# Rescheduling of the last layer's tail: a hand-laid stage order with logits and exponentials separated, expert outputs turned back through the `rowsum` bank, and the first scores shown earlier

A Trainium2 kernel in raw Bass, reviewed for correctness before it was run.

## The reference

~~~python
import numpy as np
import jax
import jax.numpy as jnp
def _softmax(x, axis=-1):
    return jax.nn.softmax(x, axis=axis)
def _gelu(x):
    return jax.nn.gelu(x, approximate=True)
def _silu(x):
    return jax.nn.silu(x)
def _sigmoid(x):
    return jax.nn.sigmoid(x)
def _layernorm(x, axis=-1, eps=1e-05):
    m = jnp.mean(x, axis=axis, keepdims=True)
    v = jnp.var(x, axis=axis, keepdims=True)
    return (x - m) / jnp.sqrt(v + eps)
def _scatter_add(tgt, idx, src, axis=0):
    return tgt.at[idx].add(src)
def _segment_sum(src, seg, n):
    return jax.ops.segment_sum(src, seg, n)
kernel_name = 'mk_adj_ffn_d2_adj_r2_734776'
def setup_inputs(seed: int=0):
    np.random.seed(seed)
    _w = jnp.asarray
    def _rec_inputs():
        import jax
        import jax.numpy as jnp
        _gk = jax.random.key(seed)
        x = -0.000929 + 1 * jax.random.normal(jax.random.fold_in(_gk, 1), (2048, 128), jnp.float32)
        _a = jax.random.bernoulli(jax.random.fold_in(_gk, 2), 0.00195312, (2048, 2048))
        _a = jnp.logical_or(_a, jnp.eye(2048, dtype=bool))
        _af = _a.astype(jnp.float32)
        adj = _af
        return (x, adj)
    x, adj = _rec_inputs()
    def _L0_gnn_setup():
        import jax, jax.numpy as jnp
        import numpy as np
        ALPHA = 0.2
        NEG_INF = -9000000000000000.0
        LN_EPS = 1e-05
        N = 2048
        IN_F = 128
        OUT_F = 128
        HEADS = 4
        HEAD_DIM = OUT_F // HEADS
        EDGE_PROB = 0.02
        key = jax.random.key(seed)
        kx, ka, kw, kav = jax.random.split(key, 4)
        x = jax.random.normal(kx, (N, IN_F), dtype=jnp.float32)
        adj = jax.random.bernoulli(ka, EDGE_PROB, (N, N)).astype(jnp.float32)
        adj = jnp.maximum(adj, jnp.eye(N, dtype=jnp.float32))
        def xavier(k, shape, gain=1.414):
            fan_in, fan_out = (shape[0], shape[1])
            bound = gain * np.sqrt(6.0 / (fan_in + fan_out))
            return jax.random.uniform(k, shape, jnp.float32, -bound, bound)
        W = xavier(kw, (IN_F, OUT_F))
        a = xavier(kav, (2 * HEAD_DIM, 1))
        gamma = jnp.ones((OUT_F,), dtype=jnp.float32)
        beta = jnp.zeros((OUT_F,), dtype=jnp.float32)
        return {'x': x, 'adj': adj, 'W': W, 'a': a, 'gamma': gamma, 'beta': beta}
    _L0_gnn_all = _L0_gnn_setup()
    _L0_gnn_in = {k: v for k, v in _L0_gnn_all.items() if k in ('W', 'a', 'gamma', 'beta')}
    del _L0_gnn_all
    def _L0_ffn_setup():
        import jax, jax.numpy as jnp
        import numpy as np
        DIM = 128
        HEADS = 8
        NUM_KEYS = 128
        NUM_KV = NUM_KEYS ** 2
        PK_TOPK = 16
        FINAL_TOPK = 16
        DIM_KEY = DIM // 2
        P = 2
        def _pk(x, Wq_pk, pk_keys):
            b, n, _ = x.shape
            q = (x @ Wq_pk).reshape(b, n, P, HEADS, DIM_KEY).transpose(2, 0, 1, 3, 4)
            sim = jnp.einsum('pbnhd,pkhd->pbnhk', q, pk_keys)
            scores, idx = jax.lax.top_k(sim, PK_TOPK)
            idx0 = idx[0]
            idx1 = idx[1] * NUM_KEYS
            index = (idx0[..., :, None] + idx1[..., None, :]).reshape(b, n, HEADS, PK_TOPK * PK_TOPK)
            score = (scores[0][..., :, None] + scores[1][..., None, :]).reshape(b, n, HEADS, PK_TOPK * PK_TOPK)
            final_scores, pk_idx = jax.lax.top_k(score, FINAL_TOPK)
            final_indices = jnp.take_along_axis(index, pk_idx, axis=-1)
            final_scores = jax.nn.softmax(final_scores, axis=-1)
            return (final_scores, final_indices)
        key = jax.random.key(seed)
        ks = jax.random.split(key, 7)
        b, n = (2, 512)
        std = 0.02
        x = jax.random.normal(ks[0], (b, n, DIM), dtype=jnp.float32)
        Wq_pk = jax.random.normal(ks[1], (DIM, P * HEADS * DIM_KEY), dtype=jnp.float32) * std
        pk_keys = jax.random.normal(ks[2], (P, NUM_KEYS, HEADS, DIM_KEY), dtype=jnp.float32) * std
        Wq = jax.random.normal(ks[3], (DIM, HEADS * DIM), dtype=jnp.float32) * std
        keys_table = jax.random.normal(ks[4], (NUM_KV * HEADS, DIM), dtype=jnp.float32) * std
        values_table = jax.random.normal(ks[5], (NUM_KV * HEADS, DIM), dtype=jnp.float32) * std
        Wo = jax.random.normal(ks[6], (DIM * HEADS, DIM), dtype=jnp.float32) * std
        return {'x': x, 'Wq_pk': Wq_pk, 'pk_keys': pk_keys, 'Wq': Wq, 'keys_table': keys_table, 'values_table': values_table, 'Wo': Wo}
    _L0_ffn_all = _L0_ffn_setup()
    _L0_ffn_in = {k: v for k, v in _L0_ffn_all.items() if k in ('Wq_pk', 'pk_keys', 'Wq', 'keys_table', 'values_table', 'Wo')}
    del _L0_ffn_all
    def _L1_gnn_setup():
        import jax, jax.numpy as jnp
        import numpy as np
        N = 4096
        D = 128
        DENSITY = 0.02
        key = jax.random.key(seed)
        k1, k2, k3, k4 = jax.random.split(key, 4)
        inputs = jax.random.normal(k1, (N, D), dtype=jnp.float32)
        vals = jax.random.uniform(k2, (N, N), dtype=jnp.float32, minval=0.1, maxval=1.0)
        mask = jax.random.uniform(k3, (N, N), dtype=jnp.float32) < DENSITY
        adj = jnp.where(mask, vals, 0.0)
        H_v = 0.1 * jax.random.normal(k4, (D, 1), dtype=jnp.float32)
        return {'inputs': inputs, 'adj': adj, 'H_v': H_v}
    _L1_gnn_all = _L1_gnn_setup()
    _L1_gnn_in = {k: v for k, v in _L1_gnn_all.items() if k in ('H_v',)}
    del _L1_gnn_all
    def _L1_ffn_setup():
        import jax, jax.numpy as jnp
        import numpy as np
        B, K, D = (256, 16, 128)
        E = 32
        H = int(D * 0.25)
        key = jax.random.key(seed)
        ks = jax.random.split(key, 7)
        d_rs = D ** (-0.5)
        h_rs = H ** (-0.5)
        x = jax.random.normal(ks[0], (B, K, D), dtype=jnp.float32)
        router_w = jax.random.uniform(ks[1], (E, D), jnp.float32, -d_rs, d_rs)
        router_b = jax.random.uniform(ks[2], (E,), jnp.float32, -d_rs, d_rs)
        W1 = jax.random.uniform(ks[3], (E, D, H), jnp.float32, -h_rs, h_rs)
        b1 = jax.random.uniform(ks[4], (E, H), jnp.float32, -h_rs, h_rs)
        W2 = jax.random.uniform(ks[5], (E, H, D), jnp.float32, -d_rs, d_rs)
        b2 = jax.random.uniform(ks[6], (E, D), jnp.float32, -d_rs, d_rs)
        return {'x': x, 'router_w': router_w, 'router_b': router_b, 'W1': W1, 'b1': b1, 'W2': W2, 'b2': b2}
    _L1_ffn_all = _L1_ffn_setup()
    _L1_ffn_in = {k: v for k, v in _L1_ffn_all.items() if k in ('router_w', 'router_b', 'W1', 'b1', 'W2', 'b2')}
    del _L1_ffn_all
    return {'x': x, 'adj': adj, 'L0_gnn_W': _L0_gnn_in['W'], 'L0_gnn_a': _L0_gnn_in['a'], 'L0_gnn_gamma': _L0_gnn_in['gamma'], 'L0_gnn_beta': _L0_gnn_in['beta'], 'L0_ffn_Wq_pk': _L0_ffn_in['Wq_pk'], 'L0_ffn_pk_keys': _L0_ffn_in['pk_keys'], 'L0_ffn_Wq': _L0_ffn_in['Wq'], 'L0_ffn_keys_table': _L0_ffn_in['keys_table'], 'L0_ffn_values_table': _L0_ffn_in['values_table'], 'L0_ffn_Wo': _L0_ffn_in['Wo'], 'L1_gnn_H_v': _L1_gnn_in['H_v'], 'L1_ffn_router_w': _L1_ffn_in['router_w'], 'L1_ffn_router_b': _L1_ffn_in['router_b'], 'L1_ffn_W1': _L1_ffn_in['W1'], 'L1_ffn_b1': _L1_ffn_in['b1'], 'L1_ffn_W2': _L1_ffn_in['W2'], 'L1_ffn_b2': _L1_ffn_in['b2']}
def reference(x, adj, L0_gnn_W, L0_gnn_a, L0_gnn_gamma, L0_gnn_beta, L0_ffn_Wq_pk, L0_ffn_pk_keys, L0_ffn_Wq, L0_ffn_keys_table, L0_ffn_values_table, L0_ffn_Wo, L1_gnn_H_v, L1_ffn_router_w, L1_ffn_router_b, L1_ffn_W1, L1_ffn_b1, L1_ffn_W2, L1_ffn_b2):
    import jax
    import jax.numpy as jnp
    def _L0_gnn_ref(x, adj, W, a, gamma, beta):
        import jax, jax.numpy as jnp
        import numpy as np
        ALPHA = 0.2
        NEG_INF = -9000000000000000.0
        LN_EPS = 1e-05
        N = 2048
        IN_F = 128
        OUT_F = 128
        HEADS = 4
        HEAD_DIM = OUT_F // HEADS
        EDGE_PROB = 0.02
        n = x.shape[0]
        head_dim = a.shape[0] // 2
        heads = W.shape[1] // head_dim
        h = (x @ W).reshape(n, heads, head_dim)
        src = jnp.einsum('nhd,d->nh', h, a[:head_dim, 0])
        dst = jnp.einsum('nhd,d->nh', h, a[head_dim:, 0])
        e = src[:, :, None] + dst.T[None, :, :]
        e = jnp.where(e > 0, e, ALPHA * e)
        mask = adj[:, None, :] > 0
        e = jnp.where(mask, e, NEG_INF)
        attn = jax.nn.softmax(e, axis=-1)
        out = jnp.einsum('nhm,mhd->nhd', attn, h)
        out = out.reshape(n, heads * head_dim)
        mu = jnp.mean(out, axis=-1, keepdims=True)
        var = jnp.var(out, axis=-1, keepdims=True)
        out = (out - mu) / jnp.sqrt(var + LN_EPS) * gamma + beta
        return out
    def _L0_ffn_ref(x, Wq_pk, pk_keys, Wq, keys_table, values_table, Wo):
        import jax, jax.numpy as jnp
        import numpy as np
        DIM = 128
        HEADS = 8
        NUM_KEYS = 128
        NUM_KV = NUM_KEYS ** 2
        PK_TOPK = 16
        FINAL_TOPK = 16
        DIM_KEY = DIM // 2
        P = 2
        def _pk(x, Wq_pk, pk_keys):
            b, n, _ = x.shape
            q = (x @ Wq_pk).reshape(b, n, P, HEADS, DIM_KEY).transpose(2, 0, 1, 3, 4)
            sim = jnp.einsum('pbnhd,pkhd->pbnhk', q, pk_keys)
            scores, idx = jax.lax.top_k(sim, PK_TOPK)
            idx0 = idx[0]
            idx1 = idx[1] * NUM_KEYS
            index = (idx0[..., :, None] + idx1[..., None, :]).reshape(b, n, HEADS, PK_TOPK * PK_TOPK)
            score = (scores[0][..., :, None] + scores[1][..., None, :]).reshape(b, n, HEADS, PK_TOPK * PK_TOPK)
            final_scores, pk_idx = jax.lax.top_k(score, FINAL_TOPK)
            final_indices = jnp.take_along_axis(index, pk_idx, axis=-1)
            final_scores = jax.nn.softmax(final_scores, axis=-1)
            return (final_scores, final_indices)
        b, n, d = x.shape
        q = (x @ Wq).reshape(b, n, HEADS, DIM) * DIM ** (-0.5)
        kv_scores, indices = _pk(x, Wq_pk, pk_keys)
        offsets = jnp.arange(HEADS, dtype=indices.dtype) * NUM_KV
        ind = indices + offsets[None, None, :, None]
        k = jnp.einsum('bnhk,bnhkd->bnhd', kv_scores, keys_table[ind])
        v = jnp.einsum('bnhk,bnhkd->bnhd', kv_scores, values_table[ind])
        sim = jnp.einsum('bihd,bjhd->bhij', q, k)
        neg = -jnp.finfo(sim.dtype).max
        causal = jnp.tril(jnp.ones((n, n), dtype=bool))
        sim = jnp.where(causal, sim, neg)
        attn = jax.nn.softmax(sim, axis=-1)
        out = jnp.einsum('bhij,bjhd->bhid', attn, v)
        out = out.transpose(0, 2, 1, 3).reshape(b, n, HEADS * DIM)
        return out @ Wo
    def _L1_gnn_ref(inputs, adj, H_v):
        import jax, jax.numpy as jnp
        import numpy as np
        N = 4096
        D = 128
        DENSITY = 0.02
        scores = jnp.squeeze(inputs @ H_v, -1)
        mask = adj != 0.0
        logits = adj * scores[None, :]
        neg = jnp.asarray(jnp.finfo(logits.dtype).min, logits.dtype)
        logits = jnp.where(mask, logits, neg)
        m = jnp.max(logits, axis=1, keepdims=True)
        e = jnp.where(mask, jnp.exp(logits - m), 0.0)
        s = jnp.sum(e, axis=1, keepdims=True)
        weights = e / jnp.where(s > 0, s, 1.0)
        return weights @ inputs
    def _L1_ffn_ref(x, router_w, router_b, W1, b1, W2, b2):
        import jax, jax.numpy as jnp
        import numpy as np
        B, K, D = (256, 16, 128)
        E = 32
        H = int(D * 0.25)
        xf = x.reshape(-1, D)
        logits = xf @ router_w.T + router_b
        idx = jnp.argmax(logits, axis=-1)
        w1t = jnp.take(W1, idx, axis=0)
        h = jnp.einsum('nd,ndh->nh', xf, w1t) + jnp.take(b1, idx, axis=0)
        h = jax.nn.relu(h)
        w2t = jnp.take(W2, idx, axis=0)
        out = jnp.einsum('nh,nhd->nd', h, w2t) + jnp.take(b2, idx, axis=0)
        out = jax.nn.relu(out)
        return out.reshape(x.shape)
    x = x + _L0_gnn_ref(_layernorm(x, axis=-1), adj, L0_gnn_W, L0_gnn_a, L0_gnn_gamma, L0_gnn_beta)
    x = x + _L0_ffn_ref(_layernorm(x, axis=-1)[None], L0_ffn_Wq_pk, L0_ffn_pk_keys, L0_ffn_Wq, L0_ffn_keys_table, L0_ffn_values_table, L0_ffn_Wo)[0]
    x = x + _L1_gnn_ref(_layernorm(x, axis=-1), adj, L1_gnn_H_v)
    x = x + _L1_ffn_ref(_layernorm(x, axis=-1)[None], L1_ffn_router_w, L1_ffn_router_b, L1_ffn_W1, L1_ffn_b1, L1_ffn_W2, L1_ffn_b2)[0]
    return x
_drawn_inputs = setup_inputs
def setup_inputs(seed=0):
    import zlib
    import numpy as np
    out = dict(_drawn_inputs(seed))
    spreads = {'L0_gnn_gamma': (1.0, 0.2), 'L0_gnn_beta': (0.0, 0.1)}
    factors = {'L0_ffn_Wq_pk': 22.838,
     'L0_ffn_pk_keys': 8.0,
     'L0_ffn_Wq': 64.0,
     'L0_ffn_keys_table': 64.0,
     'L0_ffn_values_table': 8.0,
     'L0_ffn_Wo': 8.0,
     'L1_ffn_b1': 7.545,
     'L1_ffn_b2': 3.025}
    for name, (base, spread) in spreads.items():
        noise = np.random.default_rng([zlib.crc32(name.encode()), seed]).standard_normal(out[name].shape)
        drawn = base * np.exp(spread * noise) if base else spread * noise
        out[name] = jnp.asarray(drawn.astype(out[name].dtype))
    for name, factor in factors.items():
        out[name] = (out[name] * factor).astype(out[name].dtype)
    return out
~~~

## The kernel before

This version passed the check below.

Parts that the change does not touch are left out, as marked.

~~~python
from contextlib import ExitStack
import concourse.bass as bass
from concourse import mybir
from concourse.alu_op_type import AluOpType as ALU
F32 = mybir.dt.float32
BF16 = mybir.dt.bfloat16
U32 = mybir.dt.uint32
I32 = mybir.dt.int32
ACT = mybir.ActivationFunctionType
AX = mybir.AxisListType.X
P = 128
EPS = 1e-5
HIDE = -1e30
def chunk_widths(blocks):
    return [4] * (blocks // 4) + ([blocks % 4] if blocks % 4 else [])
def plan_steps(tiles):
    items, pending, count = [], [], dict(pair=0, kept=0, heads=0, met=0)
    def add(kind, fetch, turn_at, **what):
        item = dict(kind=kind, fetch=[], turn={}, kept=count["kept"], heads=count["heads"], met=count["met"], **what)
        for place, wanted in enumerate(fetch):
            if place in turn_at:
                item["turn"][place] = list(pending)
# ... lines 23 to 68 left out
def build_network(nc, x, adj, W, WT, a, gamma, beta, WqpkT, pkT, Wq, kv_table, Wo, Hv,
                  router_wT, router_b, W1, b1, W2, b2, out):
    N = x.shape[0]
    T = N // P
    GH, GD = 4, 32
    H, K = 8, 16
    E = router_wT.shape[1]
    EC = W1.shape[1] // P
    KEYS_PER_HEAD = kv_table.shape[0] // H
    ROW = kv_table.shape[1]
    STEPS = 4
    HW = P + 2 * GH
    SLOTS = 4
    GROUPS = H
    SLOPE = 0.2
    CH = N // 512
# ... lines 85 to 94 left out
    x1_dram = nc.dram_tensor("x1_dram", [N, P], F32, kind="Internal").ap()
    x2_dram = nc.dram_tensor("x2_dram", [N, P], F32, kind="Internal").ap()
    v_dram = nc.dram_tensor("v_dram", [N, H * P], F32, kind="Internal").ap()
    with ExitStack() as ctx:
        def sb(name, shape, dt=F32):
            return ctx.enter_context(nc.sbuf_tensor(name, shape, dt))
        def sem(name):
            return ctx.enter_context(nc.semaphore(name))
# ... lines 103 to 105 left out
        TILE_KV = 2 * H * P
# ... lines 107 to 123 left out
        WB = 544
# ... lines 125 to 205 left out
        score_part = [kv[:, 8 + a, 1024:1536].rearrange("p (t n) -> p t n", n=P) for a in range(4)]
        score_b = mix_keys[:, :]
        mix_T = sums_sb[:, :, :].rearrange("p b n -> p (b n)")
        y_T = kv[:, T - 1, 0:512]
        hid = [ring_flat[:, c * 512:(c + 1) * 512] for c in range(EC)]
        w1_sb = att_p[:, 0:E * 32]
# ... lines 212 to 216 left out
        sel_expert = dst3[0:E, 0:EC * P].rearrange("p (c n) -> p c n", c=EC)
        x3 = [o_sb[:, 4 * b:4 * b + 4, :] for b in range(2)]
        y_moe = [pt_sb[:, b, :].rearrange("p (j n) -> p j n", j=4) for b in range(2)]
        x2_in = [w_block[:, b * 512:(b + 1) * 512].rearrange("p (j n) -> p j n", j=4) for b in range(2)]
        xn3T = qT[:, 0:4, :]
# ... lines 222 to 226 left out
        rtop = best[:, :, :, :].rearrange("p a b k -> p (a b k)")[:, 0:32].rearrange("p (j k) -> p j k", j=4)
        rpos = place[:, :, :, :].rearrange("p a b k -> p (a b k)")[:, 0:32].rearrange("p (j k) -> p j k", j=4)
        rposf = placef[:, :, :, :].rearrange("p a b k -> p (a b k)")[:, 0:32].rearrange("p (j k) -> p j k", j=4)
        wide = ctx.enter_context(nc.psum_tensor("wide", [P, 2048], F32))
        turn = [ctx.enter_context(nc.psum_tensor(f"turn{i}", [P, 512], F32)) for i in range(2)]
        rowsum = ctx.enter_context(nc.psum_tensor("rowsum", [P, 512], F32))
        acc = ctx.enter_context(nc.psum_tensor("acc", [P, 512], F32))
        turnb = [t[:, :].bitcast(BF16) for t in turn]
        (c_mem, c_x, c_w, c_pk, c_ab, c_ablock, c_adj, c_ident, c_wa_in, c_wa, c_wa_sb, c_mix, c_mix_sb, c_xn, c_xT,
         c_xT_sb, c_h, c_sd, c_h_sb, c_sd_sb, c_d3, c_d3_sb, c_hide, c_pool) = [
            sem("start_" + n) for n in
            "mem x w pk ab ablock adj ident wa_in wa wa_sb mix mix_sb xn xT xT_sb h sd h_sb sd_sb d3 d3_sb hide pool".split()]
        dst_shown, dst_used, gat_bent, gat_logit, gat_exp, gat_turned, gat_copied, gat_summed, gat_out = [
            sem("gat_" + n) for n in "shown used bent logit exp turned copied summed out".split()]
        sims_made, sims_in, picks_done, top_ready, top_exp = [
            sem("pick_" + n) for n in "made in done top exp".split()]
# ... lines 243 to 248 left out
            sem("att_" + n) for n in "wqin qmade qin smade smax p turned copied omade oin".split()]
        own_s, own_max, own_p, own_turned, own_pt, own_o, own_on, own_oturned, own_ot, wo_in, y_made = [
            sem("own_" + n) for n in "s max p turned pt o on oturned ot woin ymade".split()]
        xt_in, adj_in, hide_ready, x1_made, x1_out, xn1_made, xn1T_made, xn1T_in, x1_back, x2_made, x2_out = [
            sem("mid_" + n) for n in "xt adj hide x1 x1out xn1 xn1T xn1Tin x1back x2 x2out".split()]
        hv_in, t_w, t_sel = [sem("last_" + n) for n in "hv w sel".split()]
        t_x2 = [sem(f"last_x2_{b}") for b in range(2)]
        t_out = [sem(f"last_out{b}") for b in range(2)]
        adj_row_in = [sem(f"last_adj{i}") for i in range(6)]
        score_rows, score_shown, score_in, mix_logit, mix_exp, mix_turned, mix_copied, mix_summed, mix_taken, \
            mix_back, x3_made = [sem("mix_" + n) for n in
            "rows shown in logit exp turned copied summed taken back x3".split()]
        xn3_made, xn3T_made, xn3T_in, route_made, route_hot, hot_turned, hot_in, hid_made, hid_relu, \
            moe_made, moe_relu, moe_back, moe_out = [sem("moe_" + n) for n in
            "xn3 xn3T xn3Tin route hot turned in hid relu made relu2 back out".split()]
        def token(j):
            return 4 * (j % 4) + j // 4
        def plan_last():
            order = []
            for i in range(T + 1):
                u, place = i // 4 - 1, i % 4
                if i < T:
                    order.append(("L", i))
                if u >= 0 and place == 2:
                    order.append(("B", u))
                if u >= 0 and place == 3:
                    order.append(("C", u))
                if u >= 1 and place == 0 and i < T:
                    order.append(("H", u - 1))
                if u >= 1 and place == 1:
                    order += [("Y", u - 1), ("Z", u - 1)]
                if i > 0:
                    order.append(("T", i - 1))
                if u >= 0 and place == 0:
                    order.append(("A", u))
            last = T // 4 - 1
            return order + [("H", last - 1), ("Y", last - 1), ("B", last), ("Z", last - 1), ("C", last), ("H", last),
                            ("Y", last), ("Z", last)]
        last_order = plan_last()
        FIRST = 4
        def logits_done(i):
            return max(1, i - FIRST + 2)
        def load_row(eng, i):
            eng.dma_start(adj_row[i % 6], adj[i * P:(i + 1) * P, :].rearrange("p (c n) -> p c n", c=CH))\
               .then_inc(adj_row_in[i % 6], 16)
        def tail_sync(sp):
            sp.wait_ge(codes_turned, T)
            sp.dma_start(rw_sb, router_wT).then_inc(t_w, 16)
            sp.dma_start(rb_sb, router_b.partition_broadcast(P)).then_inc(t_w, 16)
            sp.wait_ge(xn1T_made, T)
            sp.dma_start(b2_sb, b2).then_inc(t_w, 16)
            sp.wait_ge(y_made, T)
            sp.dma_start(w1_sb, W1).then_inc(t_w, 16)
            sp.dma_start(w2_sb, W2.rearrange("(c p) n -> p c n", p=P)).then_inc(t_w, 16)
            sp.wait_ge(score_shown, 2)
            load_row(sp, 5)
            sp.wait_ge(x2_out, 16 * T)
# ... lines 306 to 309 left out
            def store(u):
                sp.wait_ge(moe_out, u + 1)
                sp.dma_start(out.rearrange("(t p) d -> p t d", p=P)[:, 4 * u:4 * u + 4, :], y_moe[u % 2])\
                  .then_inc(t_out[u % 2], 16)
            load_x2(0)
            load_x2(1)
            for stage, i in last_order:
                if stage == "T" and i + 6 < T:
                    sp.wait_ge(mix_turned, CH * (i + 1))
                    load_row(sp, i + 6)
                if stage == "B" and i + 2 < T // 4:
                    load_x2(i + 2)
                if stage == "Z":
                    store(i)
            for b in range(2):
                sp.wait_ge(t_out[b], 16 * (T // 8))
        def tail_pool(pool):
            pool.wait_ge(picks_done, STEPS * T)
            pool.memset(sel_expert, 0.0)
            pool.memset(far_off[:, :], -HIDE).then_inc(c_pool, 1)
            pool.wait_ge(c_pool, 4)
            pool.affine_select(out=sel_expert.rearrange("e c (q n) -> e c q n", q=4),
                               in_=sel_expert.rearrange("e c (q n) -> e c q n", q=4),
                               compare_op=ALU.not_equal, fill=-1.0, base=0,
                               pattern=[[-4, EC], [-1, 4], [0, 32]], channel_multiplier=1).then_inc(t_sel, 1)
        def tail_tensor(pe, show_scores):
            show_scores(T - 4, T, 2)
            pe.wait_ge(score_in, 2)
            def turn_row(i):
                pe.wait_ge(mix_exp, i + 1)
                for c in range(CH):
                    after(pe, mix_copied, CH * i + c - 1)
                    for b in range(4):
                        mm = pe.transpose(turn[c % 2][:, b * P:(b + 1) * P], adj_row[i % 6][:, c, b * P:(b + 1) * P], ident[:, :])
                    mm.then_inc(mix_turned, 1)
            def sum_rows(u):
                pe.wait_ge(mix_copied, 4 * CH * (u + 1))
                for b in range(T):
                    mm = pe.matmul(acc[:, :], xn1T[:, b, :], weights_T[u % 2][b // 4][:, b % 4, :],
                                   start=(b == 0), stop=(b == T - 1))
                mm.then_inc(mix_summed, 1)
                pe.wait_ge(mix_taken, u + 1)
                after(pe, x3_made, u)
                for j in range(4):
                    mm = pe.transpose(rowsum[:, j * P:(j + 1) * P], mix_T[:, j * P:(j + 1) * P], ident[:, :])
                mm.then_inc(mix_back, 1)
            def route(u):
                pe.wait_ge(t_w, 16 * 5)
                pe.wait_ge(xn3_made, u + 1)
                after(pe, moe_relu, u)
                for j in range(4):
                    mm = pe.transpose(wide[:, 1024 + j * P:1024 + (j + 1) * P], xn3[:, j, :], ident[:, :])
                mm.then_inc(xn3T_made, 1)
                pe.wait_ge(xn3T_in, u + 1)
                after(pe, moe_out, u)
                for j in range(4):
                    mm = pe.matmul(wide[:, 1536 + j * E:1536 + (j + 1) * E], xn3T[:, j, :], rw_sb, start=True, stop=True)
                mm.then_inc(route_made, 1)
            def expert(u):
                pe.wait_ge(route_hot, u + 1)
                for j in range(4):
                    mm = pe.transpose(wide[0:E, 1024 + j * P:1024 + (j + 1) * P], onehot[:, j, :], ident[:, :])
                mm.then_inc(hot_turned, 1)
            def hidden(u):
                pe.wait_ge(hot_in, u + 1)
                pe.wait_ge(t_sel, 1)
                for c in range(EC):
                    after(pe, hid_relu, EC * u + c - 1)
                    bank = wide[:, (c % 2) * 512:(c % 2 + 1) * 512]
                    pe.matmul(bank, w1_sb[:, c * P:(c + 1) * P], xn3T.rearrange("p j n -> p (j n)"), start=True, stop=False)
                    pe.matmul(bank, sel_expert[:, c, :], onehotTb, start=False, stop=True).then_inc(hid_made, 1)
            def output(u):
                pe.matmul(wide[:, 1024:1536], b2_sb, onehotT, start=True, stop=False)
                for c in range(EC):
                    pe.wait_ge(hid_relu, EC * u + c + 1)
                    mm = pe.matmul(wide[:, 1024:1536], w2_sb[:, c, :], hid[c], start=False, stop=(c == EC - 1))
                mm.then_inc(moe_made, 1)
                pe.wait_ge(moe_relu, u + 1)
                for j in range(4):
                    mm = pe.transpose(wide[:, 1536 + j * P:1536 + (j + 1) * P], y_T[:, j * P:(j + 1) * P], ident[:, :])
                mm.then_inc(moe_back, 1)
            for stage, i in last_order:
                if stage == "T":
                    turn_row(i)
                elif stage == "A":
                    sum_rows(i)
                elif stage == "B":
                    route(i)
                elif stage == "C":
                    expert(i)
                elif stage == "H":
                    hidden(i)
                elif stage == "Y":
                    output(i)
        def tail_scalar(act):
            act.wait_ge(score_shown, 2)
            act.activation(score_b[:, 1536:2048], wide[:, 1536:2048], ACT.Copy).then_inc(score_in, 1)
            def four(bank):
                return bank.rearrange("p (j n) -> p j n", j=4)
            for stage, i in last_order:
                if stage == "L":
                    act.wait_ge(mix_logit, logits_done(i))
                    act.activation(adj_row[i % 6], adj_row[i % 6], ACT.Exp, bias=mix_nm[:, i:i + 1],
                                   accum_out=mix_sum[:, i:i + 1]).then_inc(mix_exp, 1)
                elif stage == "T":
                    u, j = i // 4, i % 4
                    after(act, mix_summed, u - 1)
                    for c in range(CH):
                        act.wait_ge(mix_turned, CH * i + c + 1)
                        act.activation(weights_T[u % 2][c][:, :, j * P:(j + 1) * P], four(turn[c % 2][:, :]), ACT.Copy)\
                           .then_inc(mix_copied, 1)
                elif stage == "A":
                    act.wait_ge(mix_summed, i + 1)
                    after(act, mix_back, i)
                    act.activation(mix_T, acc[:, :], ACT.Copy).then_inc(mix_taken, 1)
                elif stage == "B":
                    act.wait_ge(xn3T_made, i + 1)
                    act.activation(xn3T, four(wide[:, 1024:1536]), ACT.Copy).then_inc(xn3T_in, 1)
                elif stage == "C":
                    act.wait_ge(hot_turned, i + 1)
                    act.wait_ge(t_sel, 1)
                    act.activation(onehotTb, wide[0:E, 1024:1536], ACT.Relu, bias=far_off[:, 0:1], scale=HIDE)
                    act.activation(onehotT, wide[0:E, 1024:1536], ACT.Copy).then_inc(hot_in, 1)
                elif stage == "H":
                    after(act, moe_made, i)
                    for c in range(EC):
                        act.wait_ge(hid_made, EC * i + c + 1)
                        act.activation(hid[c], wide[:, (c % 2) * 512:(c % 2 + 1) * 512], ACT.Relu,
                                       bias=b1_sb[:, c:c + 1]).then_inc(hid_relu, 1)
                elif stage == "Y":
                    act.wait_ge(moe_made, i + 1)
                    after(act, moe_back, i)
                    act.activation(y_T, wide[:, 1024:1536], ACT.Relu).then_inc(moe_relu, 1)
        def tail_vector(dve, inverse_root, norm_tiles, part_scores):
            norm_tiles(T - 1, T, x1[:, :].rearrange("p (t n) -> p t n", t=1))
            part_scores(3, 3, 4).then_inc(score_rows, 1)
            dve.wait_ge(score_in, 2)
            def first_logits():
                for i in range(FIRST):
                    dve.tensor_tensor(adj_row[i][:, 3, :], adj_row[i][:, 3, :], score_b[:, 1536:2048], ALU.mult)
                dve.drain()
                for i in range(FIRST):
                    dve.tensor_tensor_reduce(adj_row[i][:, 3, :], adj_row[i][:, 3, :], first_hide[i][:, 1536:2048], 1.0, -3e38,
                                             ALU.add, ALU.max, mix_m[:, i:i + 1])
                dve.drain()
                dve.tensor_tensor(mix_m[:, 0:FIRST], mix_m[:, 0:FIRST], far_m[:, :], ALU.max)
                dve.drain()
                dve.tensor_scalar(mix_nm[:, 0:FIRST], mix_m[:, 0:FIRST], -1.0, None, ALU.mult).then_inc(mix_logit, 1)
            def logits(i):
                row = adj_row[i % 6]
                dve.wait_ge(adj_row_in[i % 6], 16 * (i // 6 + 1))
                dve.tensor_scalar(row_hide[i % 3].rearrange("p (c n) -> p c n", c=CH), row, 0.0, HIDE, ALU.is_equal, ALU.mult)
                dve.drain()
                dve.tensor_tensor(row, row, score_b.rearrange("p (c n) -> p c n", c=CH), ALU.mult)
                dve.drain()
                dve.tensor_tensor_reduce(row, row, row_hide[i % 3].rearrange("p (c n) -> p c n", c=CH), 1.0, -3e38,
# ... lines 466 to 468 left out
            def residual(u):
# ... lines 470 to 478 left out
                for j in range(4):
                    last = dve.scalar_tensor_tensor(x3[u % 2][:, j, :], rowsum[:, j * P:(j + 1) * P],
                                                    mix_r[:, 4 * u + j:4 * u + j + 1], x2_in[u % 2][:, j, :], ALU.mult, ALU.add)
                last.then_inc(x3_made, 1)
                dve.drain()
                for j in range(4):
                    dve.bn_stats(stats[:, j, :], x3[u % 2][:, j, :])
                dve.drain()
                for j in range(4):
# ... lines 488 to 490 left out
                for j in range(4):
                    last = dve.tensor_scalar(xn3[:, j, :], x3[u % 2][:, j, :], moments[:, j, 0:1], y[:, j:j + 1],
                                             ALU.subtract, ALU.mult)
                last.then_inc(xn3_made, 1)
            def expert(u):
                dve.wait_ge(route_made, u + 1)
                dve.tensor_tensor(rlog, wide[:, 1536:1536 + 4 * E].rearrange("p (j e) -> p j e", j=4),
                                  rb_sb.rearrange("p (o e) -> p o e", o=1).to_broadcast([P, 4, E]), ALU.add)
                dve.drain()
                for j in range(4):
                    dve.max(rtop[:, j, :], rlog[:, j, :])
                dve.drain()
                for j in range(4):
                    dve.max_index(rpos[:, j, :], rtop[:, j, :], rlog[:, j, :])
                dve.drain()
                dve.tensor_copy(rposf, rpos)
                dve.drain()
                dve.tensor_tensor(onehot, iota32[:, :].rearrange("p (o e) -> p o e", o=1).to_broadcast([P, 4, E]),
                                  rposf[:, :, 0:1].to_broadcast([P, 4, E]), ALU.is_equal).then_inc(route_hot, 1)
            first_logits()
            for stage, i in last_order:
                if stage == "L" and i >= FIRST:
                    logits(i)
                elif stage == "B":
                    residual(i)
                elif stage == "C":
                    expert(i)
                elif stage == "Z":
                    dve.wait_ge(moe_back, i + 1)
                    after(dve, t_out[i % 2], 16 * (i // 2))
                    dve.tensor_tensor(y_moe[i % 2], wide[:, 1536:2048].rearrange("p (j n) -> p j n", j=4), x3[i % 2],
                                      ALU.add).then_inc(moe_out, 1)
        block = ctx.enter_context(nc.Block())
        @block.sync
        def _(sp):
            xr = x.rearrange("(t p) d -> p t d", p=P)
            sp.dma_start(x_all, xr).then_inc(c_x, 16)
            sp.dma_start(wt_sb[:, :], WT).then_inc(c_wa_in, 16)
            for q in range(4):
                sp.dma_start(a_col[32 * q:32 * q + 32, :], a).then_inc(c_ab, 16)
            sp.dma_start(gat_w[:, 0:P], W).then_inc(c_w, 16)
            sp.dma_start(wqpkT_sb, WqpkT).then_inc(c_pk, 16)
            sp.dma_start(pkT_sb, pkT).then_inc(c_pk, 16)
            sp.dma_start(masked_dst, adj[0:P, :]).then_inc(c_adj, 16)
            sp.dma_start(gamma_b[:, :], gamma.partition_broadcast(P)).then_inc(c_mem, 16)
            sp.dma_start(beta_b[:, :], beta.partition_broadcast(P)).then_inc(c_mem, 16)
            sp.dma_start(b1_sb[:, :], b1).then_inc(c_mem, 16)
            sp.dma_start(wq_pair[:, :], Wq[:, 0:2 * P]).then_inc(wq_in, 16)
            sp.wait_ge(c_h, 1)
            sp.dma_start(adj_next, adj[P:2 * P, :]).then_inc(adj_in, 16)
            def store_values(pair):
                if pair % 2 == 1:
                    G = pair // 2
# ... lines 544 to 553 left out
            def own_loads(it):
# ... lines 555 to 564 left out
                sp.wait_ge(x2_made, d + 1)
                sp.dma_start(x2_dram[d * P:(d + 1) * P, :], xn1T[:, d, :] if d < T - 1 else x1[:, :]).then_inc(x2_out, 16)
            def store_all(it):
                for pair in it["fetch"]:
# ... lines 569 to 580 left out
            for it in plan:
# ... lines 582 to 586 left out
                if it["kind"] == "step":
                    if it["q"] == T - 1 and it["s"] == 0:
                        sp.wait_ge(x1_made, T)
                        sp.dma_start(hv_b, Hv.rearrange("d o -> (d o)").partition_broadcast(P)).then_inc(hv_in, 16)
                    if it["g"] is not None and it["g"] % STEPS == 0:
                        load_xt(it["g"] // STEPS)
                    if it["q"] is not None and STEPS * it["q"] + it["s"] + 1 < STEPS * T:
# ... lines 594 to 605 left out
        def _(pool):
# ... lines 607 to 631 left out
            pool.iota(iota_i[:, :], [[1, P]], base=0, channel_multiplier=0)
            pool.tensor_copy(identb[:, :], ident[:, :]).then_inc(c_pool, 1)
            pool.wait_ge(c_pool, 3)
            pool.affine_select(out=sel_head[:, :, :], in_=sel_head[:, :, :], compare_op=ALU.not_equal, fill=1.0,
# ... lines 636 to 651 left out
        def _(pe):
# ... lines 653 to 682 left out
            def sum_pair(pair):
                G = pair // 2
# ... lines 685 to 697 left out
            def turn_groups(groups):
                for G in groups:
                    pe.wait_ge(rows_copied, G + 1)
                    after(pe, rows_out, G)
                    pe.transpose(turn[1][:, 0:P], sums_sb[:, G % 2, 0:P], ident[:, :]).then_inc(rows_turned, 1)
            def fetch(pair):
                if pair is not None:
# ... lines 705 to 720 left out
            def own_keys(it):
# ... lines 722 to 724 left out
                if d == T - 1:
                    pe.wait_ge(score_in, 1)
                for h in range(H):
                    mm = pe.matmul(wide[:, h * P:(h + 1) * P], qT[:, h, :], kv[:, d, h * P:(h + 1) * P],
# ... lines 729 to 789 left out
            def step(it):
                m, p, q, s = it["g"], it["k"], it["q"], it["s"]
                pairs, turns, kept = it["fetch"], it["turn"], it["kept"]
                main = q is not None and q > 0
                after(pe, xn1T_in, it["heads"] // STEPS)
                if q is not None:
# ... lines 796 to 810 left out
                if main:
# ... lines 812 to 817 left out
                    def values_of(h):
                        return turn_and_sum(att_p, widths, p_turned, p_copied, chunks_before(q, h),
                                            lambda b: kv[:, b, (H + h) * P:(H + h + 1) * P],
                                            acc[:, (h % 2) * P:(h % 2 + 1) * P])
# ... lines 822 to 844 left out
                if it["ahead"] is not None:
                    show_head(it["ahead"])
            def show_scores(lo, hi, count):
                pe.wait_ge(score_rows, count)
                for t in range(lo, hi):
                    mm = pe.matmul(wide[:, t * P:(t + 1) * P], score_part[t // 4][:, t % 4, :], ident[:, :],
                                   start=True, stop=True)
                mm.then_inc(score_shown, 1)
            def turn_xn1(g):
                pe.wait_ge(xn1_made, g + 1)
                pe.transpose(turn[0][:, 0:P], xn_tmp[:, :], ident[:, :]).then_inc(xn1T_made, 1)
            def end(it):
                g, k = it["g"], it["k"]
                if k is not None:
                    pe.wait_ge(codes_ready, k + 1)
                    after(pe, rows_out, it["kept"])
                    pe.transpose(turn[1][:, 0:P], w_tile[:, :], ident[:, :])
                    pe.transpose(turn[1][:, P:2 * P], code_tile[:, :], ident[:, :]).then_inc(codes_turned, 1)
                fetch(it["fetch"][0])
                if k is not None:
                    pe.wait_ge(idx_ready, k + 1)
                turn_groups(it["turn"][1])
                fetch(it["fetch"][1])
                if it["last"]:
                    show_scores(0, T - 4, 1)
                fetch(it["fetch"][2])
                if it["ahead"] is not None:
                    show_head(it["ahead"])
                if g is not None:
                    turn_xn1(g)
            for it in plan:
                if it["kind"] == "graph":
                    graph(it)
                elif it["kind"] == "step":
                    step(it)
                elif it["kind"] == "end":
                    end(it)
                else:
                    own_keys(it)
            tail_tensor(pe, show_scores)
        @block.scalar
        def _(act):
            act.wait_ge(c_mix, 1)
            for i, bank in enumerate((turn[0], turn[1], rowsum, acc)):
                last = act.activation(mix_keys[:, i * 512:(i + 1) * 512], bank[:, :], ACT.Copy)
            last.then_inc(c_mix_sb, 1)
            act.wait_ge(c_xT, 1)
            act.activation(xnT_all, wide[:, 0:N], ACT.Copy).then_inc(c_xT_sb, 1)
            act.wait_ge(c_sd, 1)
            for i in range(2):
                tiles = 3 - 2 * i
                act.activation(h_all[:, (12 + 3 * i) * P:(12 + 3 * i + tiles) * P].rearrange("p (t n) -> p t n", n=P),
                               turn[i][:, 0:tiles * HW].rearrange("p (t c) -> p t c", c=HW)[:, :, 0:P], ACT.Copy)
            for b in range(4):
                last = act.activation(h_all[:, 3 * b * P:(3 * b + 3) * P].rearrange("p (t n) -> p t n", n=P),
                                      wide[:, b * 512:b * 512 + 3 * HW].rearrange("p (t c) -> p t c", c=HW)[:, :, 0:P],
                                      ACT.Copy)
            last.then_inc(c_h_sb, 1)
            act.wait_ge(c_d3, 1)
            for i in range(T // 8):
                last = act.activation(dst3[:, i * 1024:(i + 1) * 1024], turnb[i][0:96, :], ACT.Copy)
            last.then_inc(c_d3_sb, 1)
            def copy_chunks(widths, turned, copied, count, between=None):
                for q, w in enumerate(widths):
                    if q == 2 and between:
                        between()
                    act.wait_ge(turned, count + q + 1)
                    act.activation(pt_sb[:, q % 2, 0:w * P], turn[q % 2][:, 0:w * P], ACT.Copy).then_inc(copied, 1)
            def copy_group(G):
                act.wait_ge(rows_used, 4 * (G + 1))
                after(act, v_out[G % 2], 16 * (G // 2))
                after(act, rows_turned, G - 1)
                act.activation(sums_sb[:, G % 2, :], rowsum[:, 0:ROW], ACT.Copy)\
                   .then_inc(rows_copied, 1)
            def keep_groups(groups):
                for G in groups:
# ... lines 921 to 924 left out
                    act.activation(kv[:, r, 0:H * P].rearrange("p (h t) -> p t h", h=H)[:, 16 * q:16 * q + 16, :],
                                   turn[1][:, 0:P].rearrange("p (u h) -> p u h", h=H), ACT.Copy).then_inc(rows_out, 1)
            def fetch(pair):
                if pair is not None and pair % 2 == 1:
                    copy_group(pair // 2)
            def own_keys(it):
# ... lines 931 to 980 left out
            def step(it):
                m, p, q, s = it["g"], it["k"], it["q"], it["s"]
                pairs, turns = it["fetch"], it["turn"]
                main = q is not None and q > 0
                if q == T - 1 and s >= 2:
                    act.wait_ge(o_made, met(q, 4) // 2)
                    load_row(act, 2 * s - 4)
                    load_row(act, 2 * s - 3)
                if q is not None:
                    n = STEPS * q + s
                    act.wait_ge(q_made, n + 1)
                    act.activation(qT[:, 2 * s:2 * s + 2, :], turn[0][:, 0:2 * P].rearrange("p (e n) -> p e n", e=2),
                                   ACT.Copy, scale=float(P) ** -0.5).then_inc(q_in, 1)
                if p is not None:
                    act.wait_ge(sims_made, p + 1)
                    after(act, picks_done, p)
                    act.activation(sims[:, :, :], turn[1][:, :].rearrange("p (c n) -> p c n", c=4), ACT.Copy)\
                       .then_inc(sims_in, 1)
                fetch(pairs[0])
# ... lines 1000 to 1003 left out
                def exps(h):
# ... lines 1005 to 1007 left out
                    act.activation(att_p[:, 0:q * P], wide[:, 0:q * P], ACT.Exp, bias=att_nm[:, h:h + 1],
                                   accum_out=att_sum[:, h:h + 1]).then_inc(p_made, 1)
                if main and m is None:
                    exps(2 * s)
                if m is not None:
                    copy_chunks([4] * CH, gat_turned, gat_copied, m * CH, (lambda: exps(2 * s)) if main else None)
                if p is not None:
                    act.wait_ge(top_ready, p + 1)
# ... lines 1016 to 1020 left out
                    exps(2 * s + 1)
                    copy_chunks(chunk_widths(q), p_turned, p_copied, chunks_before(q, 2 * s + 1))
                bend_ahead(it)
            def bend_ahead(it):
                if it["ahead"] is not None:
                    bend(it["ahead"], att_p[:, 0:N])
            def take_xn1(g):
                act.wait_ge(xn1T_made, g + 1)
                act.activation(xn1T[:, g, :], turn[0][:, 0:P], ACT.Copy).then_inc(xn1T_in, 1)
            def end(it):
                g, k = it["g"], it["k"]
                if k is not None:
                    act.wait_ge(codes_turned, k + 1)
                    after(act, rows_used, 4 * GROUPS * (k - 1))
                    act.activation(wT[:, k % 2, :], turn[1][:, 0:P], ACT.Copy)
                    act.activation(idxT[:, k % 2, :], turn[1][:, P:2 * P], ACT.Copy).then_inc(idx_ready, 1)
                if it["last"]:
                    load_row(act, 4)
                fetch(it["fetch"][0])
                keep_groups(it["turn"][1])
                fetch(it["fetch"][1])
                if it["last"]:
                    act.wait_ge(score_shown, 1)
                    act.activation(score_b[:, 0:1536], wide[:, 0:1536], ACT.Copy).then_inc(score_in, 1)
                fetch(it["fetch"][2])
                bend_ahead(it)
                if g is not None:
                    take_xn1(g)
            for it in plan:
                if it["kind"] == "graph":
                    graph(it)
                elif it["kind"] == "step":
                    step(it)
                elif it["kind"] == "end":
                    end(it)
                else:
                    own_keys(it)
            tail_scalar(act)
        @block.vector
        def _(dve):
            def inverse_root(var, n):
                v, y, q, z = (rs[:, i, 0:n] for i in range(4))
# ... lines 1063 to 1068 left out
                for _ in range(3):
# ... lines 1070 to 1074 left out
                    dve.drain()
                return y
            def norm(dst, src):
                dve.bn_stats(stats[:, 0, :], src)
# ... lines 1079 to 1081 left out
                y = inverse_root(moments[:, 0, 1:2], 1)
                return dve.tensor_scalar(dst, src, moments[:, 0, 0:1], y, ALU.subtract, ALU.mult)
            dve.memset(dst_nat[:, 0:768], 0.0)
            dve.memset(dst_nat2[:, 0:768], 0.0)
# ... lines 1086 to 1370 left out
            def far_logits():
                take_sums()
                dve.wait_ge(score_in, 1)
                for i in range(FIRST):
                    dve.wait_ge(adj_row_in[i], 16)
# ... lines 1376 to 1431 left out
def kernel(x, adj, L0_gnn_W, L0_gnn_a, L0_gnn_gamma, L0_gnn_beta, L0_ffn_Wq_pk, L0_ffn_pk_keys, L0_ffn_Wq,
# ... lines 1433 to 1437 left out
    D = L0_ffn_Wq_pk.shape[0]
# ... lines 1439 to 1456 left out
    for name, v in arrays.items():
        in_maps[f"in_{name}"] = v
        args.append(nc.dram_tensor(f"in_{name}", v.shape, mybir.dt.from_np(v.dtype), kind="ExternalInput").ap())
    args.append(nc.dram_tensor("out_0", x.shape, F32, kind="ExternalOutput").ap())
# ... lines 1461 to 1464 left out
~~~

## The change

The tail's `plan_last` becomes an explicit order in which the vector engine's logits ("L") and the scalar engine's exponentials ("E") are separate stages, so each engine can run ahead and the expert work fills the gaps. The expert output's transposes move from the fourth bank of `wide` to `rowsum`. The `route` stage then no longer has its own wait for the previous group's output, and the last group can be routed before the group before it is finished. The score broadcast in the last `end` item is also moved ahead of the fetches, so the first logits can start earlier.

~~~diff
--- before.py
+++ after.py
@@ -263,28 +263,21 @@
             "xn3 xn3T xn3Tin route hot turned in hid relu made relu2 back out".split()]
         def token(j):
             return 4 * (j % 4) + j // 4
         def plan_last():
-            order = []
-            for i in range(T + 1):
-                u, place = i // 4 - 1, i % 4
-                if i < T:
-                    order.append(("L", i))
-                if u >= 0 and place == 2:
-                    order.append(("B", u))
-                if u >= 0 and place == 3:
-                    order.append(("C", u))
-                if u >= 1 and place == 0 and i < T:
-                    order.append(("H", u - 1))
-                if u >= 1 and place == 1:
-                    order += [("Y", u - 1), ("Z", u - 1)]
-                if i > 0:
-                    order.append(("T", i - 1))
-                if u >= 0 and place == 0:
-                    order.append(("A", u))
             last = T // 4 - 1
-            return order + [("H", last - 1), ("Y", last - 1), ("B", last), ("Z", last - 1), ("C", last), ("H", last),
-                            ("Y", last), ("Z", last)]
+            order = [("E", 0), ("E", 1), ("T", 0), ("E", 2), ("T", 1), ("L", 4), ("E", 3), ("T", 2), ("L", 5), ("T", 3), ("L", 6),
+                     ("L", 7), ("E", 4), ("E", 5), ("E", 6), ("E", 7)]
+            for u in range(last):
+                r = 4 * u + 4
+                order += [("A", u), ("T", r), ("T", r + 1), ("B", u)]
+                if u < last - 1:
+                    order += [("L", r + 4), ("T", r + 2), ("C", u), ("L", r + 5), ("T", r + 3), ("E", r + 4), ("H", u),
+                              ("L", r + 6), ("E", r + 5), ("L", r + 7), ("E", r + 6), ("Y", u), ("Z", u), ("E", r + 7)]
+                else:
+                    order += [("T", r + 2), ("C", u), ("T", r + 3)]
+            return order + [("A", last), ("H", last - 1), ("B", last), ("Y", last - 1), ("C", last), ("Z", last - 1),
+                            ("H", last), ("Y", last), ("Z", last)]
         last_order = plan_last()
         FIRST = 4
         def logits_done(i):
             return max(1, i - FIRST + 2)
@@ -341,28 +334,27 @@
                     after(pe, mix_copied, CH * i + c - 1)
                     for b in range(4):
                         mm = pe.transpose(turn[c % 2][:, b * P:(b + 1) * P], adj_row[i % 6][:, c, b * P:(b + 1) * P], ident[:, :])
                     mm.then_inc(mix_turned, 1)
-            def sum_rows(u):
+            def sum_rows(u, shown):
                 pe.wait_ge(mix_copied, 4 * CH * (u + 1))
                 for b in range(T):
                     mm = pe.matmul(acc[:, :], xn1T[:, b, :], weights_T[u % 2][b // 4][:, b % 4, :],
                                    start=(b == 0), stop=(b == T - 1))
                 mm.then_inc(mix_summed, 1)
                 pe.wait_ge(mix_taken, u + 1)
                 after(pe, x3_made, u)
+                after(pe, moe_out, shown)
                 for j in range(4):
                     mm = pe.transpose(rowsum[:, j * P:(j + 1) * P], mix_T[:, j * P:(j + 1) * P], ident[:, :])
                 mm.then_inc(mix_back, 1)
             def route(u):
                 pe.wait_ge(t_w, 16 * 5)
                 pe.wait_ge(xn3_made, u + 1)
-                after(pe, moe_relu, u)
                 for j in range(4):
                     mm = pe.transpose(wide[:, 1024 + j * P:1024 + (j + 1) * P], xn3[:, j, :], ident[:, :])
                 mm.then_inc(xn3T_made, 1)
                 pe.wait_ge(xn3T_in, u + 1)
-                after(pe, moe_out, u)
                 for j in range(4):
                     mm = pe.matmul(wide[:, 1536 + j * E:1536 + (j + 1) * E], xn3T[:, j, :], rw_sb, start=True, stop=True)
                 mm.then_inc(route_made, 1)
             def expert(u):
@@ -385,30 +377,32 @@
                     mm = pe.matmul(wide[:, 1024:1536], w2_sb[:, c, :], hid[c], start=False, stop=(c == EC - 1))
                 mm.then_inc(moe_made, 1)
                 pe.wait_ge(moe_relu, u + 1)
                 for j in range(4):
-                    mm = pe.transpose(wide[:, 1536 + j * P:1536 + (j + 1) * P], y_T[:, j * P:(j + 1) * P], ident[:, :])
+                    mm = pe.transpose(rowsum[:, j * P:(j + 1) * P], y_T[:, j * P:(j + 1) * P], ident[:, :])
                 mm.then_inc(moe_back, 1)
+            shown = 0
             for stage, i in last_order:
                 if stage == "T":
                     turn_row(i)
                 elif stage == "A":
-                    sum_rows(i)
+                    sum_rows(i, shown)
                 elif stage == "B":
                     route(i)
                 elif stage == "C":
                     expert(i)
                 elif stage == "H":
                     hidden(i)
                 elif stage == "Y":
                     output(i)
+                    shown = i + 1
         def tail_scalar(act):
             act.wait_ge(score_shown, 2)
             act.activation(score_b[:, 1536:2048], wide[:, 1536:2048], ACT.Copy).then_inc(score_in, 1)
             def four(bank):
                 return bank.rearrange("p (j n) -> p j n", j=4)
             for stage, i in last_order:
-                if stage == "L":
+                if stage == "E":
                     act.wait_ge(mix_logit, logits_done(i))
                     act.activation(adj_row[i % 6], adj_row[i % 6], ACT.Exp, bias=mix_nm[:, i:i + 1],
                                    accum_out=mix_sum[:, i:i + 1]).then_inc(mix_exp, 1)
                 elif stage == "T":
@@ -508,18 +502,18 @@
                 dve.tensor_tensor(onehot, iota32[:, :].rearrange("p (o e) -> p o e", o=1).to_broadcast([P, 4, E]),
                                   rposf[:, :, 0:1].to_broadcast([P, 4, E]), ALU.is_equal).then_inc(route_hot, 1)
             first_logits()
             for stage, i in last_order:
-                if stage == "L" and i >= FIRST:
+                if stage == "L":
                     logits(i)
                 elif stage == "B":
                     residual(i)
                 elif stage == "C":
                     expert(i)
                 elif stage == "Z":
                     dve.wait_ge(moe_back, i + 1)
                     after(dve, t_out[i % 2], 16 * (i // 2))
-                    dve.tensor_tensor(y_moe[i % 2], wide[:, 1536:2048].rearrange("p (j n) -> p j n", j=4), x3[i % 2],
+                    dve.tensor_tensor(y_moe[i % 2], rowsum[:, :].rearrange("p (j n) -> p j n", j=4), x3[i % 2],
                                       ALU.add).then_inc(moe_out, 1)
         block = ctx.enter_context(nc.Block())
         @block.sync
         def _(sp):
@@ -859,15 +853,15 @@
                     pe.wait_ge(codes_ready, k + 1)
                     after(pe, rows_out, it["kept"])
                     pe.transpose(turn[1][:, 0:P], w_tile[:, :], ident[:, :])
                     pe.transpose(turn[1][:, P:2 * P], code_tile[:, :], ident[:, :]).then_inc(codes_turned, 1)
+                if it["last"]:
+                    show_scores(0, T - 4, 1)
                 fetch(it["fetch"][0])
                 if k is not None:
                     pe.wait_ge(idx_ready, k + 1)
                 turn_groups(it["turn"][1])
                 fetch(it["fetch"][1])
-                if it["last"]:
-                    show_scores(0, T - 4, 1)
                 fetch(it["fetch"][2])
                 if it["ahead"] is not None:
                     show_head(it["ahead"])
                 if g is not None:
@@ -1035,14 +1029,13 @@
                     act.activation(wT[:, k % 2, :], turn[1][:, 0:P], ACT.Copy)
                     act.activation(idxT[:, k % 2, :], turn[1][:, P:2 * P], ACT.Copy).then_inc(idx_ready, 1)
                 if it["last"]:
                     load_row(act, 4)
+                    act.wait_ge(score_shown, 1)
+                    act.activation(score_b[:, 0:1536], wide[:, 0:1536], ACT.Copy).then_inc(score_in, 1)
                 fetch(it["fetch"][0])
                 keep_groups(it["turn"][1])
                 fetch(it["fetch"][1])
-                if it["last"]:
-                    act.wait_ge(score_shown, 1)
-                    act.activation(score_b[:, 0:1536], wide[:, 0:1536], ACT.Copy).then_inc(score_in, 1)
                 fetch(it["fetch"][2])
                 bend_ahead(it)
                 if g is not None:
                     take_xn1(g)
~~~

## The check

The check is the build for the chip, then a run in the instruction-level simulator with its race detector on. The run must end, and the outputs must be finite and agree with the reference within bounds. The ways it can end:

A. it passes
B. a data race: two accesses to the same memory (SBUF, PSUM or DRAM) that nothing orders, a PSUM bank conflict among them
C. a semaphore race: a wait that different increments can meet, or an increment or clear that is not ordered with a wait and can change what the wait sees
D. deadlock or hang: instructions wait on each other for ever, whether the build finds the cycle, the simulator stops, or the run times out
E. NaN or inf turns up in an output or on the way
F. wrong values: finite, but they differ from the reference by more than the check allows
G. a read of memory that was never written or still holds another tile's data, or an access out of bounds
H. the build refuses the kernel: no space, an operand or instruction that the hardware rules do not allow, or a check of the builder such as low-precision accumulation
I. the chip stops the program with an error

## The review, before the run

The sizes are T = 16, CH = 4, EC = 8, last = 3. The new order expands to L4–15, E0–15, T0–15 and A/B/C/H/Y/Z 0–3, each once.

**Per-engine order at the end**
- PE: …A2 T12 T13 B2 T14 C2 T15 A3 H2 B3 Y2 C3 H3 Y3.
- DVE: …L15 Z1 B2 C2 B3 C3 Z2 Z3.
- ACT: the same order as PE, with the E stages between; E15 comes before A2.

**Deadlock in the tail**
- `mix_logit` reaches 1 after `first_logits` and i−2 after L i, which matches `logits_done(i)`.
- Row i+6 is loaded after T i. L6 needs T0, L11 needs T5 and L15 needs T9, and all of these come earlier on PE and SP.
- SP reaches `store(0)` before loading row 14. Z0 precedes L12 on DVE, so that wait resolves.
- A1 waits for `moe_out` 1 and A2 for 2. Z0 and Z1 need only Y0 and Y1, which PE has already passed. No cycle found.

**`wide[:, 1024:1536]`**
- `after(pe, moe_relu, u)` is gone from `route`.
- For u ≤ 2, Y(u−1) precedes B(u) on PE and itself waits for `moe_relu`.
- For B3 before Y2, the prior reader is ACT's C2, closed by `hot_in` in H2. Y2 then follows `pe.wait_ge(xn3T_in, u + 1)` in B3. C3 follows Y2's `moe_relu` wait. Safe.

**`wide[:, 1536:…]`**
- Within the stages of the new order it now holds only routing logits. `expert(u-1)` on PE waits for `route_hot`, after DVE read the bank. Safe.

**SBUF buffers**
- `xn3T` is rewritten at B3, after H2's reads.
- `onehotT` is rewritten at C3, after Y2.
- `hid` is guarded by `moe_made`, `y_T` by `moe_back`, `mix_T` by `mix_back`, and `weights_T` by `mix_summed`.
- `x3` is touched only by DVE in the tail code shown, and Z0 precedes B2 while Z1 precedes B3. All safe.

**`rowsum`, the place that deserves the least trust**
- It now has two PE writers, the `mix_back` transposes in `sum_rows` and the `moe_back` transposes in `output`. It has two DVE readers, `residual` and stage Z.
- A(u) over an earlier Z: `after(pe, moe_out, shown)` covers it, with shown = 0, 1, 2, 2.
- Y(u) over `residual`: B(u) waits for `xn3_made`, and Y2 follows B3, which waits for 4. Covered.
- Y(u) over Z(u−1): Y1 follows A1 (`moe_out` ≥ 1) and Y2 follows A2 (`moe_out` ≥ 2). Y3 needs `moe_out` ≥ 3, but A3 runs before Y2, so its `shown` is still 2. No later PE line waits on `moe_out`.

Indirect paths from Z2 to Y3 were searched:
- `output(3)` waits for `hid_relu` and `moe_relu`, both from ACT.
- ACT's C3, H3 and Y3 wait for `hot_turned`, `hid_made`, `moe_made`, `moe_back` and `t_sel`, none of which comes from DVE.
- PE's last wait on DVE is `pe.wait_ge(route_hot, u + 1)` in C3. DVE raises it in `expert(3)`, one stage before Z2.
- Z2's own `moe_out` increment is consumed only by SP's `store(2)`.

So DVE's Z2 read of `rowsum[:, :]` and PE's Y3 transposes into all 512 columns of that bank are unordered. The old code covered this with `after(pe, moe_out, u)` in `route(3)`, which the change removed.

In time Z2 probably finishes first, because PE still has sixteen hidden and nine output matmuls to run. The values would then come out right. Nothing enforces that, and a detector that works from semaphores should report it. The Trainium skill's PSUM page says a TensorE write and a VectorE access on the same bank and quadrant must be guarded by a semaphore, since the hardware does not arbitrate.

**`end`**
- PE and ACT move the score work to matching places, and `score_rows` still guards it. `fetch` and `turn_groups`, as far as shown, use `rowsum` and `turn[1]`, not `wide`.
- DVE's part of the `end` item is not shown. A `score_rows` increment that depended on the same item's fetches would hang, which is unlikely.

**Numerics:** arithmetic, shapes and dtypes are unchanged.

Chances: A 8%, B 81%, C 1%, D 5%, E 1%, F 2%, G 1%, H 0.5%, I 0.5%.

Forecast: B

## The result

The version failed with a data race.

~~~text
PsumBankConflict: PSUM bank conflict (core 0): PE WRITE(rowsum) and the earlier DVE READ(rowsum) both use PSUM bank 6, partitions 0-31, and nothing orders them: the earlier instruction is DVE instruction #5018 and engine PE is only synchronized with DVE instructions through #5017. Two engines may not access one 2048-byte PSUM bank within the same 32-partition quadrant at the same time, reads included and whether or not their bytes overlap (here partitions 0-127 on DVE and 0-127 on PE): the bank is one single-ported RAM per partition and the hardware does not arbitrate. On trn2 the NEFF runs to completion and NRT reports TRAINIUM_NC_ERROR_TYPE_PSUM_COLLISION (NRT_EXEC_COMPLETED_WITH_ERR, code 1004), a colliding read can return corrupted data and a colliding Activation or DVE write is mostly dropped; measured for every pairing of a PE write, an Activation read or write and a DVE read or write in one block, clean across quadrants and across banks. Order the two with a semaphore wait, or put them on different banks. (neuron-cc's scheduler fences such pairs, in a pass concourse does not run; Tile serializes the accesses to each PSUM bank.)
Prior Instruction I-30718 : DVE TensorTensor wait:S[last_out0]>=16 out=[dt.float32@pt_sb_set:[[1024, 128], [1, 512]]] in=[dt.float32@rowsum_set:[[512, 128], [1, 512]], dt.float32@o_sb_set:[[1024, 128], [1, 512]]] op=AluOpType.add  update:S[moe_out]++1
Current Instruction I-18813 :  PE Matmult wait:S[moe_relu2]>=4 out=[dt.float32@rowsum_set:[[512, 128], [1, 128]]] in=[dt.float32@ident_set:[[128, 128], [1, 128]], dt.float32@kv_set+30720:[[32768, 128], [1, 128]]] start_tensor_calc=True stop_tensor_calc=True is_transpose=True tile_size=(128, 128) tile_position=(0, 0) 
~~~

## The repair

A later version passed the same check. Against the failing version:

~~~diff
--- before.py
+++ after.py
@@ -371,18 +371,19 @@
                     pe.matmul(bank, w1_sb[:, c * P:(c + 1) * P], xn3T.rearrange("p j n -> p (j n)"), start=True, stop=False)
                     pe.matmul(bank, sel_expert[:, c, :], onehotTb, start=False, stop=True).then_inc(hid_made, 1)
             def output(u):
                 pe.matmul(wide[:, 1024:1536], b2_sb, onehotT, start=True, stop=False)
                 for c in range(EC):
                     pe.wait_ge(hid_relu, EC * u + c + 1)
                     mm = pe.matmul(wide[:, 1024:1536], w2_sb[:, c, :], hid[c], start=False, stop=(c == EC - 1))
                 mm.then_inc(moe_made, 1)
                 pe.wait_ge(moe_relu, u + 1)
+                after(pe, moe_out, u)
                 for j in range(4):
                     mm = pe.transpose(rowsum[:, j * P:(j + 1) * P], y_T[:, j * P:(j + 1) * P], ident[:, :])
                 mm.then_inc(moe_back, 1)
             shown = 0
             for stage, i in last_order:
                 if stage == "T":
                     turn_row(i)
                 elif stage == "A":
                     sum_rows(i, shown)
~~~

## Why

**The fault.** The change moves the expert output's transposes into `rowsum`. In `output(u)` PE now writes `rowsum[:, j * P:(j + 1) * P]`, and DVE's stage Z reads `rowsum[:, :]` and raises `moe_out`. PE must therefore not write group 3's expert output into `rowsum` before DVE has finished Z2.

**Which instructions collided.** The DVE TensorTensor waits for `S[last_out0]>=16`. That is `after(dve, t_out[i % 2], 16 * (i // 2))` with i = 2, so it is Z2. The PE transpose waits for `S[moe_relu2]>=4`, which is `pe.wait_ge(moe_relu, u + 1)` with u = 3. It reads `kv_set+30720`, which is 15 × 2048, the start of `y_T = kv[:, T - 1, 0:512]`. It is the first transpose of Y3.

**Why nothing orders them.** The end of the new order, as PE runs it, is A2, B2, C2, A3, H2, B3, Y2, C3, H3, Y3, with T stages between.

- PE's only waits on `moe_out` are `after(pe, moe_out, shown)` in `sum_rows`. A1 gets 1, A2 gets 2 and A3 gets 2, because A3 comes before Y2 sets `shown` to 3.
- After A3 no PE line waits on `moe_out`. The value 3, which Z2 raises, is never waited for by PE.
- PE's last wait on DVE is `pe.wait_ge(route_hot, u + 1)` in C3. DVE raises `route_hot` in its own C3, one stage before Z2.
- PE's later waits in H3 and Y3 are on ACT or Pool increments. None of ACT's waits in C3, H3 and Y3 is on DVE.

The message agrees: Z2 is DVE instruction #5018, and PE is synchronized only through #5017.

**What the old code had.** Before the change, `after(pe, moe_out, u)` stood in `route(u)`, so B3 waited for Z2 and Y3 came after B3. The change deleted that line. Under the new order it could not simply return there. B3 comes before Y2 on PE. PE in B3 would wait for `moe_out` 3 from Z2, and Z2 waits for `moe_back` 3, which PE raises later, in Y2. That would be a deadlock (not run).

**The repair.** The only changed line is `after(pe, moe_out, u)` in `output`, just before the transposes. For u = 3 it asks for `moe_out` 3, so Z2 has finished before PE writes `rowsum`. It closes no cycle: Z2 needs `moe_back` from Y2, which PE has already passed. For u = 1 and 2 it adds nothing, since A1 and A2 already wait for 1 and 2.

This cures the fault, because a semaphore now orders the read and the write, and that version passed the check. The wait in `sum_rows` is still needed: A1 must not overwrite `rowsum` before Z0 has read it, nor A2 before Z1.

The reordered `end`, the split of L from E and the lost `after(pe, moe_relu, u)` have no part in the reported conflict. The repair left them as they were.

**Not settled.** The message reports missing order. It does not show that the two accesses would have met in time.

## On a chip

It could do harm. The tool message and the Trainium skill's PSUM page say that a PE write and a DVE read in one bank and quadrant at the same time raise a collision error (status 1004) and can corrupt the read. Whether it would happen here depends on timing that no run shows, since PE has C3's transposes, sixteen hidden matmuls and nine output matmuls between `route_hot` and the write.

## The review in hindsight

The review forecast B and named the pair that the tool reported: DVE's Z2 read of `rowsum` and PE's Y3 transposes. The deciding step was taking the writes of the newly shared bank against the earlier reads with `u` filled in, instead of accepting `shown` as a general guard. That gave `shown` = 0, 1, 2, 2 and left Y3 needing a `moe_out` of 3 that no PE line waited for.

It then searched the indirect paths through ACT and SP before calling the accesses unordered, and it found that the old cover was `after(pe, moe_out, u)` in `route(3)`. The remark that Z2 would probably finish first in time was rightly not taken as order. The review shows no real flaw. It did not say where the missing wait should go, nor that putting the old line back in `route` would close a cycle under the new order.

## What to carry to other kernels

When a result moves to another PSUM bank, list every writer and reader of the new bank and find the semaphore wait for each pair on two different engines, with the last trip of the loop worked out in numbers. When a wait is deleted, ask which later accesses on that engine it was also ordering. A guard placed in one stage covers another only while the stage order holds, so recheck it in the epilogue, and put the wait directly before the write it protects. Order in time is not enough: any two engines on one bank and quadrant need a semaphore between them.
